# A change to a kernel

A Trainium2 kernel in raw Bass. Each change is traced through the code before it is run; then its result is given, and at the end why.

## The inputs

From the reference program:

~~~python
kernel_name = 'mk_gnn_resnorm_d4_gnn_r32_19a5b2'
~~~

The reference program's inputs, by name, type and shape:

~~~text
x: float32 [50000, 96]
src: int32 [25000]
dst: int32 [25000]
edge_attr_32: float32 [25000, 32]
L0_gnn_W1: float32 [96, 96]
L0_gnn_b1: float32 [96]
L0_gnn_W2: float32 [96, 96]
L0_gnn_b2: float32 [96]
L2_gnn_W1_msg: float32 [96, 96]
L2_gnn_W1_edge: float32 [32, 96]
L2_gnn_W1_root: float32 [96, 96]
L2_gnn_b1: float32 [96]
L2_gnn_W2_msg: float32 [96, 96]
L2_gnn_W2_edge: float32 [32, 96]
L2_gnn_W2_root: float32 [96, 96]
L2_gnn_b2: float32 [96]
L3_gnn_w2: float32 [2, 96, 96]
L3_gnn_b2: float32 [96]
L3_gnn_w3: float32 [3, 96, 96]
L3_gnn_b3: float32 [96]
L3_gnn_w4: float32 [4, 96, 96]
L3_gnn_b4: float32 [96]
L3_gnn_attn_w: float32 [288, 3]
L3_gnn_attn_b: float32 [3]
L3_gnn_fus_w: float32 [288, 96]
L3_gnn_fus_b: float32 [96]
L3_gnn_bn_gamma: float32 [96]
L3_gnn_bn_beta: float32 [96]
~~~

## The kernel

This version passes the check below. Parts that the changes do not touch are left out, as marked.

~~~python
import concourse.bass as bass
from concourse import mybir
from contextlib import ExitStack
F32 = mybir.dt.float32
F16 = mybir.dt.float16
BF16 = mybir.dt.bfloat16
I32 = mybir.dt.int32
U8 = mybir.dt.uint8
ALU = mybir.AluOpType
ACT = mybir.ActivationFunctionType
AX = mybir.AxisListType
N, E, C, DE = 50000, 25000, 96, 32
P = 128
Q = 4
GRP = P * Q
GROUPS = -(-E // GRP)
TILES = -(-N // GRP)
EP, NP = GROUPS * GRP, TILES * GRP
R = 7
# ... lines 20 to 25 stand in the diff
KEEP = 1.0 - ALPHA
EPS = 1e-5
BIG = 3.0e38
FAR = 1 << 17
IDX = GROUPS * Q
def build(nc, t):
    ctx = ExitStack()
    with ctx:
        sb = lambda n, s, d=F32: ctx.enter_context(nc.sbuf_tensor(n, s, d))
        pb = lambda n: ctx.enter_context(nc.psum_tensor(n, [P, 512], F32))
        sem = lambda n: ctx.enter_context(nc.semaphore(n))
        dram = lambda n, s: nc.dram_tensor(n, s, F32, kind="Internal").ap()
        aug = dram("aug", (NP, TW))
        hop_tab = dram("hop_tab", (NP + 2 * EP, C))
        x2_tab = dram("x2_tab", (NP, C))
        c1_tab = dram("c1_tab", (NP, C))
        x3_tab = dram("x3_tab", (NP, C))
        u3_tab = dram("u3_tab", (NP, C))
# ... lines 44 to 50 stand in the diff
        keep = sb("keep", [P, EP], U8)
        src_i = sb("src_i", [P, IDX], I32)
        dst_i = sb("dst_i", [P, IDX], I32)
        put_i = sb("put_i", [P, IDX], I32)
        hop_i = [sb("hopa_i", [P, IDX], I32), sb("hopb_i", [P, IDX], I32)]
        q_i = sb("q_i", [P, IDX], I32)
        sd_in = sb("sd_in", [P, IDX])
        w_hop = sb("w_hop", [P, IDX])
        w_out = sb("w_out", [P, IDX])
# ... lines 60 to 62 left out
        G = sb("G", [P, R, Q * TW])
        sc = sb("sc", [P, 3, GRP])
        eps_col = sb("eps_col", [P, 1])
        tmp = sb("tmp", [P, 2, QC])
# ... lines 67 to 70 left out
        def carve(at, cols, parts=P):
# ... lines 72 to 74 left out
        ps = ctx.enter_context(nc.psum_tensor("ps", [P, 8, 512], F32))
        bank = [ps[:, b, :] for b in range(8)]
        pin, pout, pmm = bank[0:3], bank[3:6], bank[6:8]
# ... lines 78 to 81 left out
        put = [sem(f"put{j}") for j in range(R)]
# ... lines 83 to 87 left out
        scanned = sem("scanned")
        tout = sem("tout")
        done = sem("done")
        freed = sem("freed")
        keeps = sem("keeps")
        pool_turn = sem("pool_turn")
        wr = [sem(f"wr{j}") for j in range(R)]
        ld = [sem(f"ld{j}") for j in range(R)]
        st = [sem(f"st{j}") for j in range(R)]
        def ge(eng, s, v):
            if isinstance(v, int) and v <= 0:
                return
            eng.wait_ge(s, v)
# ... lines 101 to 103 left out
            def step(self, ins):
                ins.then_inc(self.s, 1)
                self.n += 1
                self.eng.wait_ge(self.s, self.at + self.n)
# ... lines 108 to 112 left out
        def loop(eng, n, body, name=None, steps=0, first=True):
            at = chain_at[name] if name else 0
# ... lines 115 to 128 left out
        def barrier(eng, name):
            k = barriers["n"].get(name, 0) + 1
            barriers["n"][name] = k
            eng.drain().then_inc(bar, 1)
            eng.wait_ge(bar, 5 * k)
        S3, GAP3 = [0, 1, 0, 1, 0, 1, 2], [3, 3, 2, 2, 2, 2, 7]
        S2, GAP2 = [0, 1, 0, 1, 0, 1, 0], [1, 3, 2, 2, 2, 2, 2]
        def rows(tab, i, j, base=0, w=None):
            part = tab[bass.ds(i * (R * GRP) + (j * GRP + base), GRP), :]
            if w is not None:
                part = part[:, w[0]:w[1]]
            return part.rearrange("(p q) c -> p q c", p=P)
        def at(i, j, w, n=None, off=0):
            return bass.ds(i * (R * w) + (j * w + off), n or w)
        def v3(ap, w=C):
            return ap.rearrange("p (q c) -> p q c", c=w)
        def spread(ap):
            return ap.unsqueeze(2).to_broadcast([P, Q, C])
        SUM0, DSTS, HOP1, HOP2, HOPL, MAX1, MAX2, CHEB1, CHEB2, CHEB3 = 0, 1, 2, 3, 17, 18, 19, 20, 21, 22
        ROUNDS = (HOPL - HOP2) // 2
        def scans(k):
            return k if isinstance(k, int) and k <= DSTS else k - 1
        SCATTERS = (SUM0, HOPL, MAX1, MAX2, CHEB3)
# ... lines 152 to 156 left out
        def pipeline(eng, n, stages, name=None, steps=0, peel=True):
            top = max(lag for lag, _ in stages)
            base = chain_at[name] if name else 0
            per = steps
# ... lines 161 to 191 left out
        LD, LD_ALL = bases([("keep", 1, GI), ("gin", 2, TI), ("appnp", 2, TI), ("max1", 1, GI), ("conv1", 2, TI),
                            ("max2", 1, GI), ("conv2", 3, TI), ("cheb3", 1, GI), ("attend", 2, TI), ("norm", 2, TI)])
        ST, ST_ALL = bases([("gin", 2, TI), ("appnp", 1, TI), ("conv1", 1, TI), ("conv2", 2, TI), ("attend", 1, TI),
                            ("norm", 1, TI)])
        WR, WR_ALL = bases([("hops", 1, GI * HOPS), ("cheb1", 2, GI), ("cheb2", 2, GI)])
        PUT, PUT_ALL = bases([(k, Q, GI) for k in SCATTERS])
        def ring(start, cols, n=R, parts=P):
            return [carve(start + s * cols, cols, parts) for s in range(n)], start + n * cols
# ... lines 200 to 231 left out
        late0 = o
        d_x, o = ring(o, QC)
        d_z, o = ring(o, QC)
        d_w, o = ring(o, QC)
        d_t, o = ring(o, GRP, 3)
        d_y, o = ring(o, QC)
        d_s, o = ring(o, 4 * Q)
# ... lines 239 to 268 stand in the diff
            "gin": "summed turned copied mixed1 relued mixed2 used centred squared reduced rooted final",
# ... lines 270 to 283 stand in the diff
        block = ctx.enter_context(nc.Block())
        @block.sync
        def _(sp):
            sp.dma_start(src_i[:, :], t["src"].rearrange("(t p q) -> p t q", p=P, q=Q)).then_inc(setup_ld, 16)
            sp.dma_start(dst_i[:, :], t["dst"][1:EP + 1].rearrange("(t p q) -> p t q", p=P, q=Q)).then_inc(setup_ld, 16)
            sp.dma_start(put_i[:, :], t["dst"][2:EP + 2].rearrange("(t p q) -> p t q", p=P, q=Q)).then_inc(setup_ld, 16)
# ... lines 290 to 293 left out
            def load_dst(i, j, ch):
                ge(sp, keeps, cnt(i, j) - R + 1)
                sp.dma_start(keep_ld[j].bitcast(I32)[0:C, :], t["dst"][bass.ds(i * (R * GRP) + j * GRP, GRP + 1)].partition_broadcast(C)).then_inc(ld[j], 16)
# ... lines 297 to 304 left out
            def dense(ph, loads, stores, per=1):
                def load(i, j, ch):
                    ge(sp, dsem[ph, "used"], per * (cnt(i, j) - R + 1))
                    for dst, src, w in loads:
                        sp.dma_start(v3(dst[j], w), rows(src, i, j)).then_inc(ld[j], 16)
                def store(i, j, ch):
                    ge(sp, dsem[ph, "final"], cnt(i, j) + 1)
                    for src, dst, w in stores:
                        sp.dma_start(rows(dst, i, j), v3(src[j], w)).then_inc(st[j], 16)
                pipeline(sp, TI, [(0, load), (R, store)])
                for j in range(R):
                    sp.wait_ge(st[j], ST[ph] + 16 * len(stores) * TI)
                barrier(sp, "sp")
            dense("gin", [(gin_x, t["x"], C), (gin_z, agg_tab, C)], [(gin_o, hop_tab, C), (gin_a, aug, TW)])
            barrier(sp, "sp")
            def hop_store(k, h, parity):
# ... lines 321 to 329 left out
                sp.sem_inc(table_written, 1)
# ... lines 331 to 336 left out
            sp.dma_start(out_sc_[0], sc_keep_dram).then_inc(one["prep_ld"], 16)
            for n in range(2):
                sp.dma_start(w_mix[n][0:C, :], t[f"conv{n}_msg"]).then_inc(one["prep_ld"], 16)
                sp.dma_start(w_mix[n][C:P, :], t[f"conv{n}_edge"]).then_inc(one["prep_ld"], 16)
                sp.dma_start(w_root[n][0:C, :], t[f"conv{n}_root"]).then_inc(one["prep_ld"], 16)
                sp.dma_start(w_root[n][C:C + 1, :], t[f"conv{n}_b"].rearrange("(o c) -> o c", o=1)).then_inc(one["prep_ld"], 16)
            dense("appnp", [(d_x, hop_tab, C), (d_z, agg_tab, C)], [(d_o, x2_tab, C)])
            for n, (k, ph) in enumerate(((MAX1, "max1"), (MAX2, "max2"))):
# ... lines 345 to 351 stand in the diff
                    sp.wait_ge(one["cleared"], 2)
                pipeline(sp, GI, [(0, load_edges)])
                sp.wait_ge(one["zeroed"], 16 * (TILES + 2 + GROUPS))
                barrier(sp, "sp")
                if n == 0:
# ... lines 357 to 362 stand in the diff
                    sp.dma_start(rows(p_slot, i, j, w=(n * C, n * C + C)), v3(cheb_a[j])).then_inc(wr[j], 16)
                    sp.dma_start(rows(q_tab[n], i, j), v3(cheb_b[j])).then_inc(wr[j], 16)
                with sp.Fori(0, GI) as i:
                    for j in range(R):
                        store_cheb(i, j, None)
                for j in range(R):
# ... lines 369 to 386 stand in the diff
        def _(pl):
            ch = straight(pl, "pool")
            ch.step(nc.gpsimd.memset(ident[:, :], 0.0))
            ch.step(nc.gpsimd.affine_select(out=ident[:, :], in_=ident[:, :], compare_op=ALU.not_equal, fill=1.0,
# ... lines 391 to 397 left out
            pl.sem_inc(one["idents"], 1)
            end_straight(ch, "pool")
            def gather(k, table, w):
                def f(i, j, ch=None):
                    pl.wait_ge(staged, k * GROUPS + cnt(i, j) + 1)
                    pl.sem_inc(pool_turn, 1)
                    for q in range(Q):
                        pl.indirect_dma_start(G[:, j, q * w:q * w + w], None, table,
                                              bass.IndirectOffsetOnAxis(ap=get_st[:, j, q:q + 1], axis=0)).then_inc(got[j], 16)
                return f
            def scatter(k, table, w, src):
                def f(i, j, ch=None):
                    if isinstance(k, int) and k == SUM0:
                        pl.wait_ge(one["zeroed"], 16 * TILES)
# ... lines 412 to 418 stand in the diff
                    for q in range(Q):
                        pl.indirect_dma_start(table, bass.IndirectOffsetOnAxis(ap=put_st[:, j, q:q + 1], axis=0),
                                              src[j][:, q * w:q * w + w], None, bounds_check=NP - 1, oob_is_err=False).then_inc(put[j], 16)
                return f
            def scatter_pass(k, table, w, to, tw, src):
                pipeline(pl, GI, [(0, gather(k, table, w)), (R, scatter(k, to, tw, src))])
                for j in range(R):
                    pl.wait_ge(put[j], PUT[k] + 64 * GI)
                barrier(pl, "pool")
# ... lines 428 to 433 left out
            barrier(pl, "pool")
            barrier(pl, "pool")
            gather_pass(DSTS, aug, TW)
            barrier(pl, "pool")
            gather_pass(HOP1, aug, TW)
            barrier(pl, "pool")
# ... lines 440 to 442 left out
            scatter_pass(HOPL, hop_tab, C, agg_tab, C, out_rows)
            barrier(pl, "pool")
            scatter_pass(MAX1, x2_tab, C, agg_tab, C, out_rows)
# ... lines 446 to 463 stand in the diff
                        pe.wait_ge(before, g + 1)
                    ge(pe, got[j], 64 * (k * GI + i + 1))
# ... lines 466 to 484 stand in the diff
                pe.wait_ge(one["hot"], cnt(i, j) + 1)
                for q in range(Q):
                    row = onehot[q].bitcast(F16).rearrange("p (k n) -> p k n", k=2)
                    for k in range(2):
                        first = isinstance(i, int) and i == 0 and j == 0 and q == 0
                        last = nc.tensor.matmul(pmm[k][0:TILES, :], row[:, k, GRP:GRP + TILES], row[:, k, 0:GRP],
                                                start=first, stop=False, skip_group_check=True)
                last.then_inc(one["histed"], 1)
# ... lines 493 to 503 left out
            for n, d in enumerate((6, 7, 8)):
                for q in range(Q):
                    last = nc.tensor.transpose(bank[3 + n][:, q * TILES:(q + 1) * TILES], deg[d][0:TILES, q::Q], ident[0:TILES, 0:TILES])
            last.then_inc(one["step_pe"], 1)
            barrier(pe, "pe")
            def dturn(ph, src, ready, w=C, k=0):
                def f(i, j, ch):
                    if ready is None:
                        pe.wait_ge(ld[j], LD[ph] + 16 * nload[ph] * (i + 1))
                    else:
                        pe.wait_ge(dsem[ph, ready], cnt(i, j) + 1)
                    ge(pe, dsem[ph, "copied"], cnt(i, j) - GAP3[j] + 1)
                    for q in range(Q):
                        last = nc.tensor.transpose(pin[S3[j]][0:C, q * P:(q + 1) * P], src[j][:, q * C:q * C + C], ident[:, :])
                    last.then_inc(dsem[ph, "turned"], 1)
                return f
            def product(ph, lhs, weights, ready):
                def f(i, j, ch):
                    pe.wait_ge(dsem[ph, ready], cnt(i, j) + 1)
                    ge(pe, dsem[ph, "used"], cnt(i, j) - GAP2[j] + 1)
                    for q in range(Q):
                        last = nc.tensor.matmul(pmm[S2[j]][:, q * C:q * C + C], lhs[S3[j]][0:C + 1, q * P:(q + 1) * P], weights[0:C + 1, :],
                                                start=True, stop=True)
                    last.then_inc(dsem[ph, "mixed2"], 1)
# ... lines 528 to 537 left out
            def scan_pass(k, before=None):
                a, b = turn(k, before=before), turn_back(k)
                with pe.Fori(0, GI) as i:
                    for j in range(R):
                        a(i, j)
                        b(i, j)
# ... lines 544 to 551 left out
            pe.wait_ge(one["prep_ld"], 16 * 10)
            for n, (k, ph) in enumerate(((MAX1, "max1"), (MAX2, "max2"))):
                def mix(i, j, ch):
                    g = n * GROUPS + cnt(i, j)
                    pe.wait_ge(moved, GROUPS + g + 1)
                    pe.wait_ge(ld[j], LD[ph] + 16 * (i + 1))
                    ge(pe, scanned, scans(k) * GROUPS + cnt(i, j) - GAP2[j] + 1)
                    nc.tensor.matmul(pmm[S2[j]][0:C, :], w_mix[n], mix_r[S3[j]][:, :], start=True, stop=True).then_inc(mixed, 1)
                pipeline(pe, GI, [(0, turn(k, extra="max")), (0, mix), (0, turn_back(k))])
                barrier(pe, "pe")
# ... lines 562 to 570 stand in the diff
                    rows_out = C + 1 if kk == 0 else C
                    lhs = wh[0][0:C, (filt_at[n] + m) * (C + 1):(filt_at[n] + m) * (C + 1) + rows_out]
                    nc.tensor.matmul(bank[kk][0:rows_out, col:col + C], lhs, fus[0][0:C, n * C:(n + 1) * C],
                                     start=True, stop=True, skip_group_check=True)
            for kk in range(4):
                who = [n for n, (filt, _) in enumerate(FEATS) if kk in filt]
                rows_out = C + 1 if kk == 0 else C
                for x, n in enumerate(who):
                    s0 = (filt_at[n] + kk) * (C + 1)
                    last = nc.tensor.matmul(bank[4 + kk][0:rows_out, 0:3], wh[0][0:C, s0:s0 + rows_out], att[0][0:C, n * 3:n * 3 + 3],
# ... lines 581 to 613 stand in the diff
                last = nc.tensor.matmul(bank[0][:, n * C:(n + 1) * C], bn_wide[n][0:C, :], ident[0:C, 0:C], start=True, stop=True)
            last.then_inc(one["step_pe"], 1)
            barrier(pe, "pe")
            barrier(pe, "pe")
        @block.scalar
        def _(act):
            def stage(k, idx):
                def f(i, j, ch=None):
                    ge(act, taken, k * GROUPS + cnt(i, j) - R + 1)
                    nc.scalar.copy(get_st[:, j, :], idx[:, at(i, j, Q)]).then_inc(staged, 1)
                return f
            def finish(k, evacuate=True):
                def f(i, j, ch=None):
                    ge(act, put[j], PUT[k] + 64 * i)
                    nc.scalar.copy(put_st[:, j, :], put_i[:, at(i, j, Q)]).then_inc(put_ready, 1)
                    if evacuate:
                        act.wait_ge(tout, scans(k) * GROUPS + cnt(i, j) + 1)
                        nc.scalar.copy(out_r[:, j, :], pout[S3[j]][:, 0:QC]).then_inc(freed, 1)
                return f
# ... lines 633 to 649 left out
            def copied(ph, dst):
                def f(i, j, ch):
                    act.wait_ge(dsem[ph, "turned"], cnt(i, j) + 1)
                    ge(act, dsem[ph, "mixed1" if ph == "gin" else "mixed2"], cnt(i, j) - GAP3[j] + 1)
                    nc.scalar.copy(dst[S3[j]][0:C, :], pin[S3[j]][0:C, :]).then_inc(dsem[ph, "copied"], 1)
                return f
            def squares(ph, src, sq):
                def f(i, j, ch):
                    act.wait_ge(dsem[ph, "centred"], cnt(i, j) + 1)
                    ge(act, dsem[ph, "reduced"], cnt(i, j) - GAP3[j] + 1)
                    nc.scalar.activation(sq[S3[j]], src[j], ACT.Square).then_inc(dsem[ph, "squared"], 1)
                return f
            def roots(ph, s):
                def f(i, j, ch):
                    act.wait_ge(dsem[ph, "reduced"], cnt(i, j) + 1)
                    nc.scalar.activation(s[j][:, 3 * Q:4 * Q], s[j][:, 2 * Q:3 * Q], ACT.Sqrt, bias=eps_col[:, :], scale=1.0 / C).then_inc(dsem[ph, "rooted"], 1)
# ... lines 666 to 685 left out
            for n, k in enumerate((MAX1, MAX2)):
                pipeline(act, GI, [(0, stage(k, src_i)), (R, finish(k))])
                barrier(act, "act")
                ph = f"conv{n + 1}"
# ... lines 690 to 712 stand in the diff
            barrier(act, "act")
            pipeline(act, TI, [(0, squares("norm", d_y, d_sq)), (1, roots("norm", d_s))])
            barrier(act, "act")
        @block.vector
        def _(dve):
# ... lines 718 to 741 left out
            def keep_flags(i, j, ch):
                dve.wait_ge(ld[j], LD["keep"] + 16 * (i + 1))
                row = keep_ld[j].bitcast(I32)
                V.tensor_tensor(keep[0:C, at(i, j, GRP)], row[0:C, 1:GRP + 1], row[0:C, 0:GRP], ALU.is_equal).then_inc(keeps, 1)
            def onehots(i, j, ch):
                ge(dve, one["histed"], cnt(i, j))
                for q in range(Q):
                    row = onehot[q].bitcast(F16).rearrange("p (k n) -> p k n", k=2)
                    for n in range(2):
# ... lines 751 to 764 stand in the diff
                    if isinstance(k, int) and k == SUM0:
                        dve.wait_ge(keeps, cnt(i, j) + 1)
                    ge(dve, tout, g - GAP3[j] + 1)
                    ge(dve, scanned, g)
                    V.tensor_tensor_scan(sc[0:C, S3[j], :], m, src, sc[0:C, S3[j - 1], GRP - 1:GRP], *ops).then_inc(scanned, 1)
                return f
# ... lines 771 to 797 left out
            for n in range(3):
                last = V.tensor_copy(node_sc[:, n, :].rearrange("p (t q) -> p q t", q=Q),
# ... lines 800 to 808 left out
                def f(i, j, ch):
                    dve.wait_ge(dsem[ph, "squared"], cnt(i, j) + 1)
                    V.tensor_reduce(s[j][:, 2 * Q:3 * Q], v3(sq[S3[j]]), AX.X, ALU.add).then_inc(dsem[ph, "reduced"], 1)
                return f
            def scaled(ph, y, s, ch, i, j, out, nst):
# ... lines 814 to 849 left out
            def hop(k, h, old, last=False):
                sc_f = scan(k)
# ... lines 852 to 901 left out
                def f(i, j, ch):
                    scaled(ph, d_y, d_s, ch, i, j, d_o, nst).then_inc(dsem[ph, "final"], 1)
# ... lines 904 to 916 left out
            for n, k in enumerate((MAX1, MAX2)):
# ... lines 918 to 925 left out
                def conv_res(i, j, ch):
                    dve.wait_ge(dsem[ph, "mixed2"], cnt(i, j) + 1)
                    dve.wait_ge(ld[j], LD[ph] + 16 * nload[ph] * (i + 1))
                    if n:
# ... lines 930 to 932 left out
                        V.tensor_tensor(a, a, d_w[j], ALU.add).then_inc(dsem[ph, "used"], 1)
                        dve.wait_ge(dsem[ph, "used"], cnt(i, j) + 1)
                        centre(ph, d_y, d_s, ch, j, None)
                    else:
                        V.tensor_tensor(d_y[j], pmm[S2[j]][:, 0:QC], d_z[j], ALU.add).then_inc(dsem[ph, "used"], 1)
                        dve.wait_ge(dsem[ph, "used"], cnt(i, j) + 1)
                        ge(dve, st[j], ST[ph] + 16 * i)
                        V.scalar_tensor_tensor(d_o[j], d_y[j], 0.01, d_y[j], ALU.mult, ALU.max).then_inc(dsem[ph, "final"], 1)
                def conv_out(i, j, ch):
                    ch.step(scaled(ph, d_y, d_s, ch, i, j, d_o, 2))
                    V.tensor_tensor(v3(d_u[j]), v3(d_o[j]), spread(out_sc_[0][:, at(i, j, Q)]), ALU.mult).then_inc(dsem[ph, "final"], 1)
                if n:
                    pipeline(dve, TI, [(1, conv_res), (2, reduce(ph, d_sq, d_s)), (3, conv_out)], "dve", steps=R * 6)
# ... lines 946 to 982 stand in the diff
            V.tensor_scalar(H(0, 1), W(0, 1), -1.0, None, ALU.mult)
            V.tensor_tensor(H(1, 0), W(1, 0), W(1, 2), ALU.subtract)
            V.tensor_scalar(H(1, 1), W(1, 1), -1.0, None, ALU.mult)
# ... lines 986 to 990 left out
            for n in range(3):
                c = filt_at[n] * (C + 1) + C
                last = V.tensor_copy(wh[0][0:C, c:c + 1], wb[0][0:C, n:n + 1])
            ch.step(last)
            dve.sem_inc(one["step_dve"], 1)
            dve.wait_ge(one["step_pe"], 3)
            for kk in range(4):
                kr = C + 1 if kk == 0 else C
                V.tensor_copy(w_feat[kk][0:kr, LOGIT:LOGIT + 3], bank[4 + kk][0:kr, 0:3])
# ... lines 1000 to 1036 stand in the diff
            ch.step(V.bn_stats(stats[0][0:C, (TILES - 1) * 6:TILES * 6], pmm[S2[R - 1]][0:C, :].rearrange("c (q p) -> c q p", q=Q)[:, :, 0:real]))
            end_straight(ch, "dve")
            barrier(dve, "dve")
            ch = straight(dve, "dve")
            b_ = bn[0][0:C, :]
            ch.step(V.bn_aggr(b_[:, 0:2], stats[0][0:C, :]))
            dve.sem_inc(one["step_dve"], 1)
# ... lines 1044 to 1067 left out
def kernel(**inp):
# ... lines 1069 to 1080 left out
    arrays = {
        "x": padded(a["x"], NP, 0),
        "src": padded(a["src"], EP, N),
        "dst": padded(a["dst"], EP + 1, N, front=(-1,)),
        "edge_t": np.ascontiguousarray(padded(a["edge_attr_32"], EP, 0).T),
        "gin_w1": a["L0_gnn_W1"], "gin_b1": a["L0_gnn_b1"], "gin_w2": a["L0_gnn_W2"], "gin_b2": a["L0_gnn_b2"],
# ... lines 1087 to 1095 stand in the diff
        for part, name in (("msg", "_msg"), ("edge", "_edge"), ("root", "_root")):
            arrays[f"conv{n}_{part}"] = a[f"L2_gnn_W{n + 1}{name}"]
        arrays[f"conv{n}_b"] = a[f"L2_gnn_b{n + 1}"]
    arrays = {k: np.ascontiguousarray(v) for k, v in arrays.items()}
# ... lines 1100 to 1108 left out
~~~

## The check

Each version is built for the chip and then run in the instruction-level simulator with its race detector on. The run must end, and the outputs must be finite and agree with the reference within bounds. A version can fail by a data race, a semaphore race, a deadlock, NaN or inf, wrong values, a read of memory that it has not written, or a refusal by the build. The simulator fills memory that was never written with NaN and refuses most reads of bytes that still belong to an earlier tile. The race detector takes semaphore waits and drains, with what follows from them, as order. Queue order serves between TensorE's matmuls and transposes, except in the row-tile case below; on another engine it does not order a compute instruction's write after an earlier compute instruction's read, whatever the distance. It also counts as data races, when nothing orders them, two engines on one PSUM bank and 32-partition quadrant, reads included; two matmuls from different row tiles of one tiling mode into one bank and quadrant; and two Pool instructions in which different Q7 cores both read or both write the same 16 partitions, the cores being counted from each operand's start partition. A wait on an engine's compute instruction covers its earlier compute instructions. Most reads of SBUF or PSUM bytes last written under another tensor's name are refused, padding included.

## Change 1, to the kernel above

~~~diff
--- before.py
+++ after.py
@@ -20,6 +20,7 @@
 GI, TI = GROUPS // R, TILES // R
 assert GI * R == GROUPS and TI * R == TILES
 QC = Q * C
+FW = 3 * C + 3
 TW = 100
 HOPS = 16
 ALPHA = 0.1
@@ -44,7 +45,7 @@
         agg_tab = dram("agg_tab", (NP, C))
         q_tab = [dram("q1_tab", (EP + GRP, C)), dram("q2_tab", (EP + GRP, C))]
         p_slot = dram("p_slot", (EP, 2 * C))
-        p_tab = dram("p_tab", (NP, 3 * C))
+        f_tab = dram("f_tab", (NP, FW))
         h_tab = dram("h_tab", (NP, C))
         sc_keep_dram = dram("out_sc_keep", (P, TILES * Q))
         ident = sb("ident", [P, P])
@@ -239,30 +240,33 @@
         d_sq, o = ring(o, QC, 3)
         d_o, o = ring(o, QC)
         d_u, o = ring(o, QC)
-        zeros2, _ = ring(late0, 2 * Q * 3 * C, 1)
+        zeros2, _ = ring(late0, 2 * Q * FW, 1)
         o = late0
-        w_feat, o = ring(o, 291, 4)
+        w_feat, o = ring(o, FW, 4)
+        bn, o = ring(o, 16, 1)
+        late1 = o
         cheb_a, o = ring(o, QC)
         cheb_b, o = ring(o, QC)
-        cheb_p, o = ring(o, 3 * QC)
-        o = late0 + 4 * 291
+        cheb_p, o = ring(o, 3 * QC, 3)
+        cheb_t, o = ring(o, GRP, 6)
+        cheb_f, o = ring(o, Q * FW)
+        o = late1
         a_x, o = ring(o, QC)
-        a_p, o = ring(o, 3 * QC)
-        a_t, o = ring(o, GRP, 12)
+        a_f, o = ring(o, Q * FW)
+        a_t, o = ring(o, GRP, 3)
         a_h, o = ring(o, QC)
         a_s, o = ring(o, 8 * Q)
         stats, o = ring(o, TILES * 6, 1)
-        fus_b, o = ring(o, C, 1)
-        bn, o = ring(o, 16, 1)
-        bn_wide, o = ring(o, P, 2)
+        assert o < late1 + 20000
+        bn_wide, o = ring(late1 + 20000, P, 2)
         bn_row, o = ring(o, 2 * C, 1)
-        o = late0 + 4 * 291
+        o = late1
         wt, o = ring(o, 9 * C, 1)
         wh, o = ring(o, 9 * (C + 1), 1)
         wb, o = ring(o, 3, 1)
         att, o = ring(o, 9, 1)
         fus, o = ring(o, 3 * C, 1)
-        att_b, o = ring(o, 3, 1)
+        att_b, o = ring(o, FW, 1)
         FEATS = [((0, 1), 195), ((0, 1, 2), 99), ((0, 1, 2, 3), 0)]
         LOGIT, WIDE, filt_at = C, [291, 291, 195, 99], [0, 2, 5]
         dsem = {(ph, n): sem(f"{ph}_{n}") for ph, ns in {
@@ -270,14 +274,21 @@
             "appnp": "used centred squared reduced rooted final",
             "conv1": "turned copied mixed2 used final",
             "conv2": "turned copied mixed2 used centred squared reduced rooted final",
-            "attend": "turned copied mixed2 topped raised used turned2 final",
+            "attend": "turned copied mixed2 topped raised summed scaled shared used turned2 final",
             "norm": "used centred squared reduced rooted final"}.items() for n in ns.split()}
         one = {n: sem(n) for n in "idents hot histed cleared puts zeroed step_pe step_dve step_act prep_ld ones_set".split()}
         table_written = sem("table_written")
+        fturned = sem("fturned")
+        fcopied = sem("fcopied")
+        fmixed = sem("fmixed")
+        thirds = sem("thirds")
+        fread = sem("fread")
         outdone = sem("outdone")
         put_ready = sem("put_ready")
         KU = {SUM0: 0, HOPL: 1, MAX1: 2, MAX2: 3, CHEB3: 4}
-        OUTD = {HOPL: 0, CHEB3: GROUPS}
+        OUTD = (HOPL, CHEB3)
+        FBANK, FGAP = [4, 5, 4], [1, 3, 2]
+        FCREDIT = 4 * 2
         nload = {"gin": 2, "conv1": 2, "conv2": 3}
         def cnt(i, j):
             return i * R + j
@@ -345,7 +356,7 @@
                 def load_edges(i, j, ch):
                     ge(sp, mixed, n * GROUPS + cnt(i, j) - GAP3[j] + 1)
                     if n == 0:
-                        part = p_tab[bass.ds(i * (2 * R * GRP) + 2 * j * GRP, 2 * GRP), :].rearrange("(p q) c -> p (q c)", p=P)
+                        part = f_tab[bass.ds(i * (2 * R * GRP) + 2 * j * GRP, 2 * GRP), :].rearrange("(p q) c -> p (q c)", p=P)
                         sp.dma_start(part, zeros2[0]).then_inc(one["zeroed"], 16)
                     sp.dma_start(mix_r[S3[j]][C:P, :], t["edge_t"][:, bass.ds(i * (R * GRP) + j * GRP, GRP)]).then_inc(ld[j], 16)
                 if n == 0:
@@ -357,6 +368,13 @@
                     dense("conv1", [(d_x, x2_tab, C), (d_z, agg_tab, C)], [(d_o, c1_tab, C)])
                 else:
                     dense("conv2", [(d_x, c1_tab, C), (d_z, agg_tab, C), (d_w, x2_tab, C)], [(d_o, x3_tab, C), (d_u, u3_tab, C)])
+            for dst, src in ((wt[0][0:C, :], t["cheb_w"]), (wb[0][0:C, :], t["cheb_b"]), (att[0][0:C, :], t["att_w"]),
+                             (att_b[0][C:C + 1, :], t["att_b"].rearrange("(o c) -> o c", o=1)),
+                             (fus[0][0:C, :], t["fus_w"]),
+                             (bn[0][0:C, 4:5], t["bn_g"].rearrange("(c o) -> c o", o=1)),
+                             (bn[0][0:C, 5:6], t["bn_b"].rearrange("(c o) -> c o", o=1))):
+                sp.dma_start(dst, src).then_inc(one["prep_ld"], 16)
+            barrier(sp, "sp")
             for n, ph in enumerate(("cheb1", "cheb2")):
                 def store_cheb(i, j, ch):
                     sp.wait_ge(done, (HOPS - 1 + n) * GROUPS + cnt(i, j) + 1)
@@ -369,18 +387,11 @@
                     sp.wait_ge(wr[j], WR[ph] + 32 * GI)
                 barrier(sp, "sp")
             def load_p(i, j, ch):
-                sp.wait_ge(put[j], PUT[CHEB3] + 64 * i) if not (isinstance(i, int) and i == 0) else None
-                sp.dma_start(v3(cheb_p[j], 3 * C)[:, :, 0:2 * C], rows(p_slot, i, j)).then_inc(ld[j], 16)
+                ge(sp, fturned, 3 * (cnt(i, j) - GAP3[j] + 1))
+                sp.dma_start(v3(cheb_p[S3[j]], 3 * C)[:, :, 0:2 * C], rows(p_slot, i, j)).then_inc(ld[j], 16)
             pipeline(sp, GI, [(0, load_p)])
             barrier(sp, "sp")
-            for dst, src in ((wt[0][0:C, :], t["cheb_w"]), (wb[0][0:C, :], t["cheb_b"]), (att[0][0:C, :], t["att_w"]),
-                             (att_b[0][C:C + 1, :], t["att_b"].rearrange("(o c) -> o c", o=1)),
-                             (fus[0][0:C, :], t["fus_w"]), (fus_b[0][:, :], t["fus_b"].partition_broadcast(P)),
-                             (bn[0][0:C, 4:5], t["bn_g"].rearrange("(c o) -> c o", o=1)),
-                             (bn[0][0:C, 5:6], t["bn_b"].rearrange("(c o) -> c o", o=1))):
-                sp.dma_start(dst, src).then_inc(one["prep_ld"], 16)
-            barrier(sp, "sp")
-            dense("attend", [(a_x, x3_tab, C), (a_p, p_tab, 3 * C)], [(a_h, h_tab, C)], per=4)
+            dense("attend", [(a_x, x3_tab, C), (a_f, f_tab, FW)], [(a_h, h_tab, C)])
             barrier(sp, "sp")
             dense("norm", [(d_x, x3_tab, C), (d_z, h_tab, C)], [(d_o, t["out"], C)])
         @block.gpsimd
@@ -412,7 +423,7 @@
                     pl.wait_ge(put_ready, KU[k] * GROUPS + cnt(i, j) + 1)
                     pl.sem_inc(pool_turn, 1)
                     if k in OUTD:
-                        pl.wait_ge(outdone, OUTD[k] + cnt(i, j) + 1)
+                        pl.wait_ge(*((outdone, cnt(i, j) + 1) if k == HOPL else (fread, 4 * cnt(i, j) + 4)))
                     else:
                         pl.wait_ge(freed, scans(k) * GROUPS + cnt(i, j) + 1)
                     pl.sem_inc(pool_turn, 1)
@@ -446,18 +457,19 @@
             barrier(pl, "pool")
             scatter_pass(MAX2, c1_tab, C, agg_tab, C, out_rows)
             barrier(pl, "pool")
+            barrier(pl, "pool")
             gather_pass(CHEB1, u3_tab, C)
             barrier(pl, "pool")
             gather_pass(CHEB2, q_tab[0], C)
             barrier(pl, "pool")
-            scatter_pass(CHEB3, q_tab[1], C, p_tab, 3 * C, cheb_p)
-            barrier(pl, "pool")
+            scatter_pass(CHEB3, q_tab[1], C, f_tab, FW, cheb_f)
             barrier(pl, "pool")
             barrier(pl, "pool")
             barrier(pl, "pool")
         @block.tensor
         def _(pe):
-            def turn(k, extra=None, before=None):
+            def turn(k, extra=None, before=None, ring_=(pin, S3, GAP3)):
+                banks, S, GAP = ring_
                 def f(i, j, ch=None):
                     g = cnt(i, j)
                     if before is not None:
@@ -466,19 +478,20 @@
                     if extra == "max":
                         ge(pe, moved, (k - MAX1 + 1) * GROUPS + g - GAP3[j] + 1)
                     else:
-                        ge(pe, scanned, scans(k) * GROUPS + g - GAP3[j] + 1)
+                        ge(pe, scanned, scans(k) * GROUPS + g - GAP[j] + 1)
                     w = TW if before is not None else C
                     for q in range(Q):
-                        last = nc.tensor.transpose(pin[S3[j]][0:C, q::Q], G[:, j, q * w:q * w + C], ident[:, :])
+                        last = nc.tensor.transpose(banks[S[j]][0:C, q::Q], G[:, j, q * w:q * w + C], ident[:, :])
                     last.then_inc(taken, 1)
                 return f
-            def turn_back(k):
+            def turn_back(k, ring_=(pout, S3, GAP3)):
+                banks, S, GAP = ring_
                 def f(i, j, ch=None):
                     g = scans(k) * GROUPS + cnt(i, j)
                     pe.wait_ge(scanned, g + 1)
-                    ge(pe, freed, g - GAP3[j] + 1)
+                    ge(pe, freed, g - GAP[j] + 1)
                     for q in range(Q):
-                        last = nc.tensor.transpose(pout[S3[j]][:, q * C:q * C + C], sc[0:C, S3[j], q::Q], ident[0:C, 0:C])
+                        last = nc.tensor.transpose(banks[S[j]][:, q * C:q * C + C], sc[0:C, S3[j], q::Q], ident[0:C, 0:C])
                     last.then_inc(tout, 1)
                 return f
             def hist(i, j, ch):
@@ -562,9 +575,6 @@
                 ph = f"conv{n + 1}"
                 pipeline(pe, TI, [(0, dturn(ph, d_x, None)), (1, product(ph, d_t, w_root[n], "copied"))])
                 barrier(pe, "pe")
-            for k in (CHEB1, CHEB2, CHEB3):
-                scan_pass(k)
-                barrier(pe, "pe")
             pe.wait_ge(one["step_dve"], 4)
             for n, (filt, col) in enumerate(FEATS):
                 for m, kk in enumerate(filt):
@@ -581,33 +591,55 @@
                                             start=(x == 0), stop=(x == len(who) - 1))
             last.then_inc(one["step_pe"], 1)
             barrier(pe, "pe")
-            def a_turn(kk):
-                def f(i, j, ch):
-                    if kk == 0:
-                        pe.wait_ge(ld[j], LD["attend"] + 32 * (i + 1))
-                    ge(pe, dsem["attend", "copied"], 4 * cnt(i, j) + kk - 1)
+            for k in (CHEB1, CHEB2):
+                scan_pass(k)
+                barrier(pe, "pe")
+            def f_turn(i, j, ch):
+                for n in range(3):
+                    x = 3 * cnt(i, j) + n
+                    if n == 2:
+                        pe.wait_ge(thirds, cnt(i, j) + 1)
+                    elif n == 0:
+                        pe.wait_ge(ld[j], LD["cheb3"] + 16 * (i + 1))
+                    ge(pe, fcopied, x - FGAP[n] + 1)
                     for q in range(Q):
-                        s_ = a_x[j][:, q * C:q * C + C] if kk == 0 else a_p[j][:, q * 3 * C + (kk - 1) * C:q * 3 * C + kk * C]
-                        last = nc.tensor.transpose(bank[kk % 2][0:C, q * P:(q + 1) * P], s_, ident[:, :])
-                    last.then_inc(dsem["attend", "turned"], 1)
-                return f
+                        at_ = q * 3 * C + n * C
+                        last = nc.tensor.transpose(bank[FBANK[n]][0:C, q * P:(q + 1) * P],
+                                                   cheb_p[S3[j]][:, at_:at_ + C], ident[:, :])
+                    last.then_inc(fturned, 1)
+            def f_mix(i, j, ch):
+                pe.wait_ge(fcopied, 3 * cnt(i, j) + 3)
+                for q in range(Q):
+                    ge(pe, fread, 4 * cnt(i, j) + q - 1)
+                    for n in range(3):
+                        last = nc.tensor.matmul(bank[6 + q % 2][:, 0:WIDE[n + 1]], cheb_t[S2[j] * 3 + n][0:C, q * P:(q + 1) * P],
+                                                w_feat[n + 1][0:C, 0:WIDE[n + 1]], start=(n == 0), stop=(n == 2), skip_group_check=True)
+                    last.then_inc(fmixed, 1)
+            pe.sem_inc(fmixed, FCREDIT)
+            pipeline(pe, GI, [(0, turn(CHEB3, ring_=(bank[0:2], S2, GAP2))), (0, turn_back(CHEB3, ring_=(bank[2:4], S2, GAP2))),
+                              (1, f_turn), (1, f_mix)])
+            barrier(pe, "pe")
+            def a_turn(i, j, ch):
+                pe.wait_ge(ld[j], LD["attend"] + 32 * (i + 1))
+                ge(pe, dsem["attend", "copied"], cnt(i, j) - GAP2[j] + 1)
+                for q in range(Q):
+                    last = nc.tensor.transpose(bank[S2[j]][0:C, q * P:(q + 1) * P], a_x[j][:, q * C:q * C + C], ident[:, :])
+                last.then_inc(dsem["attend", "turned"], 1)
             def a_mix(i, j, ch):
                 pe.wait_ge(one["ones_set"], 3)
-                pe.wait_ge(dsem["attend", "copied"], 4 * cnt(i, j) + 4)
+                pe.wait_ge(dsem["attend", "copied"], cnt(i, j) + 1)
+                ge(pe, dsem["attend", "summed"], cnt(i, j))
                 for q in range(Q):
-                    ge(pe, dsem["attend", "used"], 4 * cnt(i, j) + q - 3)
-                    for kk in range(4):
-                        kr = C + 1 if kk == 0 else C
-                        last = nc.tensor.matmul(bank[2 + q][:, 0:WIDE[kk]], a_t[S3[j] * 4 + kk][0:kr, q * P:(q + 1) * P], w_feat[kk][0:kr, 0:WIDE[kk]],
-                                                start=(kk == 0), stop=(kk == 3), skip_group_check=True)
-                    last.then_inc(dsem["attend", "mixed2"], 1)
+                    last = nc.tensor.matmul(bank[2 + q][:, 0:FW], a_t[S3[j]][0:C + 1, q * P:(q + 1) * P], w_feat[0][0:C + 1, :],
+                                            start=True, stop=True)
+                last.then_inc(dsem["attend", "mixed2"], 1)
             def a_back(i, j, ch):
-                pe.wait_ge(dsem["attend", "used"], 4 * cnt(i, j) + 4)
+                pe.wait_ge(dsem["attend", "used"], cnt(i, j) + 1)
                 ge(pe, dsem["attend", "final"], cnt(i, j) - GAP2[j] + 1)
                 for q in range(Q):
                     last = nc.tensor.transpose(pmm[S2[j]][0:C, q * P:(q + 1) * P], a_h[j][:, q * C:q * C + C], ident[:, :])
                 last.then_inc(dsem["attend", "turned2"], 1)
-            pipeline(pe, TI, [(0, a_turn(0)), (0, a_turn(1)), (0, a_turn(2)), (0, a_turn(3)), (0, a_mix), (1, a_back)])
+            pipeline(pe, TI, [(0, a_turn), (1, a_mix), (2, a_back)])
             barrier(pe, "pe")
             pe.wait_ge(one["step_dve"], 6)
             for n in range(2):
@@ -690,23 +722,33 @@
                 tail = [(2, squares(ph, d_y, d_sq)), (3, roots(ph, d_s))] if n else []
                 pipeline(act, TI, [(0, copied(ph, d_t))] + tail)
                 barrier(act, "act")
+            barrier(act, "act")
             stage_pass(CHEB1, src_i)
             barrier(act, "act")
             stage_pass(CHEB2, q_i)
             barrier(act, "act")
-            pipeline(act, GI, [(0, stage(CHEB3, q_i)), (R, finish(CHEB3, evacuate=False))])
-            barrier(act, "act")
-            barrier(act, "act")
-            def a_copied(kk):
-                def f(i, j, ch):
-                    act.wait_ge(dsem["attend", "turned"], 4 * cnt(i, j) + kk + 1)
-                    ge(act, dsem["attend", "mixed2"], 4 * (cnt(i, j) - GAP3[j] + 1))
-                    nc.scalar.copy(a_t[S3[j] * 4 + kk][0:C, :], bank[kk % 2][0:C, :]).then_inc(dsem["attend", "copied"], 1)
-                return f
+            def f_copied(i, j, ch):
+                for n in range(3):
+                    act.wait_ge(fturned, 3 * cnt(i, j) + n + 1)
+                    act.wait_ge(fmixed, FCREDIT + 4 * (cnt(i, j) - GAP2[j] + 1))
+                    nc.scalar.copy(cheb_t[S2[j] * 3 + n][0:C, :], bank[FBANK[n]][0:C, :]).then_inc(fcopied, 1)
+            pipeline(act, GI, [(0, stage(CHEB3, q_i)), (R, finish(CHEB3, evacuate=False)), (R - 1, f_copied)])
+            barrier(act, "act")
+            def a_copied(i, j, ch):
+                act.wait_ge(dsem["attend", "turned"], cnt(i, j) + 1)
+                ge(act, dsem["attend", "mixed2"], cnt(i, j) - GAP3[j] + 1)
+                nc.scalar.copy(a_t[S3[j]][0:C, :], bank[S2[j]][0:C, :]).then_inc(dsem["attend", "copied"], 1)
+            def a_scaled(i, j, ch):
+                act.wait_ge(dsem["attend", "scaled"], cnt(i, j) + 1)
+                ge(act, st[j], ST["attend"] + 16 * i)
+                for q in range(Q):
+                    e = a_s[j][:, Q + 3 * q + 2:Q + 3 * q + 3]
+                    ins = nc.scalar.activation(a_h[j][:, q * C:q * C + C], a_f[j][:, q * FW:q * FW + C], ACT.Copy, scale=e)
+                ins.then_inc(dsem["attend", "shared"], 1)
             def a_exp(i, j, ch):
                 act.wait_ge(dsem["attend", "topped"], cnt(i, j) + 1)
                 nc.scalar.activation(a_s[j][:, Q:4 * Q], a_s[j][:, Q:4 * Q], ACT.Exp).then_inc(dsem["attend", "raised"], 1)
-            pipeline(act, TI, [(0, a_copied(kk)) for kk in range(4)] + [(1, a_exp)])
+            pipeline(act, TI, [(0, a_copied), (1, a_exp), (1, a_scaled)])
             barrier(act, "act")
             act.wait_ge(one["step_dve"], 5)
             nc.scalar.activation(bn[0][0:C, 2:3], bn[0][0:C, 1:2], ACT.Sqrt, bias=eps_col[0:C, :]).then_inc(one["step_act"], 1)
@@ -751,14 +793,12 @@
                         V.tensor_scalar(row[:, n, 0:GRP], iota_lo[0].bitcast(F16), lo_hi[:, 2 * n, at(i, j, Q, 1, q)], None, ALU.is_equal)
                         last = V.tensor_scalar(row[:, n, GRP:GRP + P], iota_hi[0].bitcast(F16), lo_hi[:, 2 * n + 1, at(i, j, Q, 1, q)], None, ALU.is_equal)
                 last.then_inc(one["hot"], 1)
-            def scan(k, data=None, mask=None, op=None):
-                data = data or [b[0:C, :] for b in pin]
-                slot = S3
+            def scan(k, mask=None, banks=pin, S=S3):
                 def f(i, j, ch=None):
                     g = scans(k) * GROUPS + cnt(i, j)
                     if mask is None:
                         dve.wait_ge(taken, k * GROUPS + cnt(i, j) + 1)
-                        src, m, ops = pin[S3[j]][0:C, :], keep[0:C, at(i, j, GRP)], (ALU.mult, ALU.add)
+                        src, m, ops = banks[S[j]][0:C, :], keep[0:C, at(i, j, GRP)], (ALU.mult, ALU.add)
                     else:
                         dve.wait_ge(mixed, (k - MAX1) * GROUPS + cnt(i, j) + 1)
                         src, m, ops = pmm[S2[j]][0:C, :], mask[0:C, at(i, j, GRP)], (ALU.add, ALU.max)
@@ -946,37 +986,8 @@
                 else:
                     pipeline(dve, TI, [(1, conv_res)])
                 barrier(dve, "dve")
-            for n, k in enumerate((CHEB1, CHEB2)):
-                sc_f = scan(k)
-                def cheb(i, j, ch):
-                    g = scans(k) * GROUPS + cnt(i, j)
-                    sc_f(i, j)
-                    dve.wait_ge(tout, g + 1)
-                    ge(dve, wr[j], WR["cheb1" if n == 0 else "cheb2"] + 32 * i)
-                    w = spread(w_out[:, at(i, j, Q)])
-                    V.tensor_tensor(v3(cheb_a[j]), v3(pout[S3[j]][:, 0:QC]), w, ALU.mult).then_inc(freed, 1)
-                    dve.wait_ge(freed, g + 1)
-                    V.tensor_tensor(v3(cheb_b[j]), v3(cheb_a[j]), w, ALU.mult).then_inc(done, 1)
-                with dve.Fori(0, GI) as i:
-                    for j in range(R):
-                        cheb(i, j, None)
-                barrier(dve, "dve")
-            sc_l = scan(CHEB3)
-            def cheb_last(i, j, ch):
-                g = scans(CHEB3) * GROUPS + cnt(i, j)
-                sc_l(i, j)
-                dve.wait_ge(tout, g + 1)
-                a, b = tmp[:, j % 2, :], v3(cheb_p[j], 3 * C)
-                V.tensor_tensor(v3(a), v3(pout[S3[j]][:, 0:QC]), spread(w_out[:, at(i, j, Q)]), ALU.mult).then_inc(freed, 1)
-                dve.wait_ge(freed, g + 1)
-                dve.wait_ge(ld[j], LD["cheb3"] + 16 * (i + 1))
-                V.scalar_tensor_tensor(b[:, :, 2 * C:3 * C], v3(a), -2.0, b[:, :, 0:C], ALU.mult, ALU.add).then_inc(outdone, 1)
-            with dve.Fori(0, GI) as i:
-                for j in range(R):
-                    cheb_last(i, j, None)
-            barrier(dve, "dve")
             ch = straight(dve, "dve")
-            dve.wait_ge(one["prep_ld"], 16 * 18)
+            dve.wait_ge(one["prep_ld"], 16 * 17)
             W = lambda n, m: wt[0][0:C, (filt_at[n] + m) * C:(filt_at[n] + m + 1) * C]
             H = lambda n, m: wh[0][0:C, (filt_at[n] + m) * (C + 1):(filt_at[n] + m) * (C + 1) + C]
             V.tensor_copy(H(0, 0), W(0, 0))
@@ -1000,37 +1011,73 @@
                 V.tensor_copy(w_feat[kk][0:kr, 0:C], bank[kk][0:kr, 0:C])
                 if WIDE[kk] > C + 3:
                     ch.step(V.tensor_copy(w_feat[kk][0:kr, C + 3:WIDE[kk]], bank[kk][0:kr, C + 3:WIDE[kk]]))
-            ch.step(V.tensor_tensor(w_feat[0][C:C + 1, LOGIT:LOGIT + 3], w_feat[0][C:C + 1, LOGIT:LOGIT + 3], att_b[0][C:C + 1, :], ALU.add))
+            ch.step(V.tensor_tensor(w_feat[0][C:C + 1, :], w_feat[0][C:C + 1, :], att_b[0][C:C + 1, :], ALU.add))
             end_straight(ch, "dve")
             barrier(dve, "dve")
+            for n, k in enumerate((CHEB1, CHEB2)):
+                sc_f = scan(k)
+                def cheb(i, j, ch):
+                    g = scans(k) * GROUPS + cnt(i, j)
+                    sc_f(i, j)
+                    dve.wait_ge(tout, g + 1)
+                    ge(dve, wr[j], WR["cheb1" if n == 0 else "cheb2"] + 32 * i)
+                    w = spread(w_out[:, at(i, j, Q)])
+                    V.tensor_tensor(v3(cheb_a[j]), v3(pout[S3[j]][:, 0:QC]), w, ALU.mult).then_inc(freed, 1)
+                    dve.wait_ge(freed, g + 1)
+                    V.tensor_tensor(v3(cheb_b[j]), v3(cheb_a[j]), w, ALU.mult).then_inc(done, 1)
+                with dve.Fori(0, GI) as i:
+                    for j in range(R):
+                        cheb(i, j, None)
+                barrier(dve, "dve")
+            def cheb_last(i, j, ch):
+                g = scans(CHEB3) * GROUPS + cnt(i, j)
+                dve.wait_ge(tout, g + 1)
+                a, b = tmp[:, j % 2, :], v3(cheb_p[S3[j]], 3 * C)
+                V.tensor_tensor(v3(a), v3(bank[2 + S2[j]][:, 0:QC]), spread(w_out[:, at(i, j, Q)]), ALU.mult).then_inc(freed, 1)
+                dve.wait_ge(freed, g + 1)
+                dve.wait_ge(ld[j], LD["cheb3"] + 16 * (i + 1))
+                V.scalar_tensor_tensor(b[:, :, 2 * C:3 * C], v3(a), -2.0, b[:, :, 0:C], ALU.mult, ALU.add).then_inc(thirds, 1)
+            def f_rows(i, j, ch):
+                dve.wait_ge(put_ready, KU[CHEB3] * GROUPS + cnt(i, j) + 1)
+                for q in range(Q):
+                    dve.wait_ge(fmixed, FCREDIT + 4 * cnt(i, j) + q + 1)
+                    V.tensor_copy(cheb_f[j][:, q * FW:(q + 1) * FW], bank[6 + q % 2][:, 0:FW]).then_inc(fread, 1)
+            pipeline(dve, GI, [(0, scan(CHEB3, banks=bank[0:2], S=S2)), (0, cheb_last), (1, f_rows)])
+            barrier(dve, "dve")
             for s_ in range(3):
-                V.memset(a_t[s_ * 4][C:C + 1, :], 1.0).then_inc(one["ones_set"], 1)
+                V.memset(a_t[s_][C:C + 1, :], 1.0).then_inc(one["ones_set"], 1)
             wide = ps[:, 2:2 + Q, :]
-            def a_soft(i, j, ch):
-                dve.wait_ge(dsem["attend", "mixed2"], 4 * cnt(i, j) + 4)
-                s_ = a_s[j]
-                logit = wide[:, :, LOGIT:LOGIT + 3]
+            def a_sum(i, j, ch):
+                dve.wait_ge(dsem["attend", "mixed2"], cnt(i, j) + 1)
+                s_, f_ = a_s[j], v3(a_f[j], FW)
+                logit = f_[:, :, LOGIT:LOGIT + 3]
                 e3 = s_[:, Q:4 * Q].rearrange("p (q k) -> p q k", k=3)
+                V.tensor_tensor(f_, wide[:, :, 0:FW], f_, ALU.add).then_inc(dsem["attend", "summed"], 1)
+                dve.wait_ge(dsem["attend", "summed"], cnt(i, j) + 1)
                 ch.step(V.tensor_reduce(s_[:, 0:Q], logit, AX.X, ALU.max))
                 V.tensor_tensor(e3, logit, s_[:, 0:Q].unsqueeze(2).to_broadcast([P, Q, 3]), ALU.subtract).then_inc(dsem["attend", "topped"], 1)
+            def a_soft(i, j, ch):
+                s_ = a_s[j]
+                e3 = s_[:, Q:4 * Q].rearrange("p (q k) -> p q k", k=3)
                 dve.wait_ge(dsem["attend", "raised"], cnt(i, j) + 1)
                 ch.step(V.tensor_reduce(s_[:, 4 * Q:5 * Q], e3, AX.X, ALU.add))
                 ch.step(V.reciprocal(s_[:, 4 * Q:5 * Q], s_[:, 4 * Q:5 * Q]))
-                ch.step(V.tensor_tensor(e3, e3, s_[:, 4 * Q:5 * Q].unsqueeze(2).to_broadcast([P, Q, 3]), ALU.mult))
-                ge(dve, st[j], ST["attend"] + 16 * i)
-                for n in (2, 1, 0):
+                V.tensor_tensor(e3, e3, s_[:, 4 * Q:5 * Q].unsqueeze(2).to_broadcast([P, Q, 3]), ALU.mult).then_inc(dsem["attend", "scaled"], 1)
+            def a_fuse(i, j, ch):
+                dve.wait_ge(dsem["attend", "shared"], cnt(i, j) + 1)
+                f_ = v3(a_f[j], FW)
+                for n in (1, 0):
                     col = FEATS[n][1]
                     for q in range(Q):
-                        h = a_h[j][:, q * C:q * C + C]
-                        ins = V.scalar_tensor_tensor(h, wide[:, q, col:col + C], e3[:, q, n:n + 1], fus_b[0][:, :] if n == 2 else h, ALU.mult, ALU.add)
-                        if n == 0:
-                            ins.then_inc(dsem["attend", "used"], 1)
-                        elif q == Q - 1:
-                            ch.step(ins)
+                        h, e = a_h[j][:, q * C:q * C + C], a_s[j][:, Q + 3 * q + n:Q + 3 * q + n + 1]
+                        ins = V.scalar_tensor_tensor(h, f_[:, q, col:col + C], e, h, ALU.mult, ALU.add)
+                    if n:
+                        ch.step(ins)
+                ins.then_inc(dsem["attend", "used"], 1)
             def a_stats(i, j, ch):
                 dve.wait_ge(dsem["attend", "turned2"], cnt(i, j) + 1)
                 V.bn_stats(stats[0][0:C, at(i, j, 6)], pmm[S2[j]][0:C, :]).then_inc(dsem["attend", "final"], 1)
-            pipeline(dve, TI, [(0, a_soft), (1, a_stats)], "dve", steps=R * 6)
+            pipeline(dve, TI, [(1, a_sum), (2, a_soft), (3, a_fuse), (4, a_stats)], "dve", steps=R * 4)
             ch = straight(dve, "dve")
             real = (N - (TILES - 1) * GRP) // Q
             dve.wait_ge(dsem["attend", "final"], TILES)
@@ -1087,9 +1134,9 @@
         "cheb_w": np.concatenate([w.T for n in (2, 3, 4) for w in a[f"L3_gnn_w{n}"]], axis=1),
         "cheb_b": np.stack([a[f"L3_gnn_b{n}"] for n in (2, 3, 4)], axis=1),
         "att_w": a["L3_gnn_attn_w"].reshape(3, C, 3).transpose(1, 0, 2).reshape(C, 9),
-        "att_b": a["L3_gnn_attn_b"],
+        "att_b": np.concatenate([a["L3_gnn_fus_b"], a["L3_gnn_attn_b"], a["L3_gnn_fus_b"], a["L3_gnn_fus_b"]]),
         "fus_w": a["L3_gnn_fus_w"].reshape(3, C, C).transpose(1, 0, 2).reshape(C, 3 * C),
-        "fus_b": a["L3_gnn_fus_b"], "bn_g": a["L3_gnn_bn_gamma"], "bn_b": a["L3_gnn_bn_beta"],
+        "bn_g": a["L3_gnn_bn_gamma"], "bn_b": a["L3_gnn_bn_beta"],
     }
     arrays["dst"][-1] = N + 1
     for n in range(2):
~~~

### Trace

1. Hunks, in diff order.
 - Constants: `FW = 3*C+3 = 291`; `p_tab` (288 wide) becomes `f_tab` (291 wide).
 - Carving: `zeros2`, `w_feat`, `bn`, `late1`, `cheb_p` (3 slots), `cheb_t` (6), `cheb_f`, `a_f`, `a_t` (3), `bn_wide` at `late1 + 20000`, `att_b` widened, `fus_b` gone.
 - Semaphores: `summed scaled shared`, `fturned fcopied fmixed thirds fread`, `FCREDIT = 8`.
 - SP: zeroing of `f_tab`, prep loads moved before the Chebyshev passes, `load_p` paced by `fturned`, attend loads `a_f`.
 - Pool: CHEB3 scatters `cheb_f`, gated by `fread`.
 - PE: banks 0-1 turn, 2-3 turn back, 4-5 `f_turn`, 6-7 `f_mix`; attend has lags 0, 1, 2.
 - ACT: `f_copied`, `a_scaled`; attend has lags 0, 1, 1.
 - DVE: prep moved up; `cheb_last`, `f_rows`; attend has lags 1, 2, 3, 4.
 - Host: `att_b` concatenated.

2. Sizes. GROUPS = 49, TILES = 98, R = 7, GI = 7, TI = 14. Attend from `late1`: 2688 + 8148 + 1536 + 2688 + 224 + 588 = 15872, under 20000, so the assert holds. The end is late0 + 1164 + 16 + 20000 + 256 + 192 = late0 + 21628 words; before it was late0 + 1164 + 20956 = late0 + 22120. The new carve is smaller. The Chebyshev carve reaches late1 + 20052, within that end.

3. Does `zeros2` still cover the table? A chunk is 1024 rows, 8 per partition, 8·291 = 2328 = `2 * Q * FW`; 49 chunks are 50176 = NP rows. The memset of `zeros2` is left out.

4. Prep count: 10 earlier DMAs plus 7 make 17, which matches `16 * 17`. Barriers: every engine gains one before CHEB1 and loses one after CHEB3, so the counts agree.

5. Are biases right? `att_b` is fus (0:96), attn (96:99), fus (99:195), fus (195:291). The softmax weights sum to 1, so adding the fusion bias to each block gives it once. `WIDE[1:]` = 291, 195, 99 fits `FEATS`. The values hold.

6. CHEB3 banks. `f_turn` uses bank 4 at n = 0 and 2, bank 5 at n = 1. At x = 3 (n = 0) the wait is `fcopied >= 3`, so x = 2 on bank 4 has been read; at x = 4 it is 2; at x = 5 it is 4, covering x = 3. `f_mix` at y = 4g + q waits `fread >= y - 1`, covering y - 2 on the same bank. `fmixed` begins with credit 8; `f_copied` at item 1 waits 8 + 4·(1-3+1) = 4, at item 7 waits 8 + 4·7 = 36, the end of item 6's products on `cheb_t` slot 0. These close.

7. `cheb_p` slots: `load_p` at item 7 (slot 0, gap 3) waits `fturned >= 15`, which is item 4 fully turned. `cheb_last` writes the last third only after `ld[j]`, so the same wait reaches it. `cheb_f` reuse: `f_rows` waits `put_ready`, which `finish` raises after `put[j]`. The scatter waits `fread >= 4g + 4`.

8. Can CHEB3 lock? `f_rows(g)` needs `finish(g)` at ACT turn g+7. That turn needs `stage(g+7)`, hence `taken` through item g, and `f_copied(g)` in the turn before. `f_copied(g)` needs `f_turn(g)`, at PE turn g+1 behind `turn_back(g+1)`, which needs `scan(g+1)`, behind `f_rows(g-1)`. The chain goes only to smaller items, so no cycle appears.

9. Attend slots. `a_f` is loaded after `used`; `a_turn` waits both loads, and DVE reaches them through `turned`, `copied`, `mixed2`. `a_h` is rewritten only after `st[j]`. `a_mix` waits `summed >= cnt`, so banks 2-5 have been read. The step count is 1 + 2 + 1 = 4 per item, matching `R * 4`.

10. Can the attend stages advance? The body of `pipeline` is left out, but `(lag, stage)` and its other uses (`(0, load), (R, store)`) show that at turn t a stage with lag L runs item t - L. Taking list order within a turn:
 - PE turn 0: `a_turn(0)`; turn 1: `a_turn(1)`, `a_mix(0)`; turn 2: `a_turn(2)`, `a_mix(1)`, `a_back(0)`; turn 3: `a_turn(3)`, `a_mix(2)`, `a_back(1)`.
 - DVE turn 1: `a_sum(0)`; turn 2: `a_sum(1)`, `a_soft(0)`; turn 3: `a_sum(2)`, `a_soft(1)`, `a_fuse(0)`.

11. Following the waits by value. `a_mix(0)` and `a_mix(1)` bring `mixed2` to 2; `a_mix(1)` needs `summed >= 1`, given by `a_sum(0)`. `a_back(0)` then waits `dsem["attend", "used"] >= 1`. The only increment of attend `used` is in `a_fuse`, and `a_fuse(0)` stands in DVE turn 3. Ahead of it is `a_sum(2)`, which begins `dve.wait_ge(dsem["attend", "mixed2"], cnt(i, j) + 1)`, that is 3. The third `mixed2` comes from `a_mix(2)`, which PE issues after `a_back(0)`. So `a_back(0)` needs `a_fuse(0)`, which is behind `a_sum(2)`, which needs `a_mix(2)`, which is behind `a_back(0)`. That is a cycle.

12. Does another order within a turn break it? With the deepest lag first, PE turn 2 is `a_back(0)`, `a_mix(1)`, `a_turn(2)`, and DVE turn 2 ends in `a_sum(1)`, which needs `mixed2 >= 2`, so `a_mix(1)`. `a_fuse(0)` is in DVE turn 3, behind `a_sum(1)`. The cycle stays, one item shorter. PE's stage that waits trails `a_mix` by one item, while DVE's `a_fuse` trails `a_sum` by two. The removed code had `used` raised in `a_soft` at lag 0, so `a_back` at lag 1 was safe there.

13. Does an instruction queue help? The Trainium skill's PSUM page says MATMULs start and complete in program order and the VectorE queue is strict FIFO; neither a transpose nor its wait is passed by a later matmul. ACT cannot free it: it owns `copied`, `raised` and `shared`, not `used` or `mixed2`.

14. `a_scaled(0)` on ACT is served: `a_soft(0)` needs `a_sum(1)` ahead of it, so `a_mix(1)`, which runs in list order. Its operands are SBUF with a `[P, 1]` scale, a form the ScalarE page allows.

15. Weighing: the CHEB3 rewrite closes at each buffer and count, and no race was found before attend. The attend cycle is met at item 0 on every schedule and under either stage order. The forecast is that PE stops at `a_back(0)` and DVE at an `a_sum` ahead of `a_fuse(0)`, with the run never ending.

Verdict before the run: it deadlocks (chance of passing: 5 in 100).

### Result

The version deadlocked.

~~~text
DeadlockException: Deadlock detected!
simulate(): machine quiescent with 25 timeline(s) still parked — deadlock:
  core 0 I-11729: parked on SemWait { wait: SyncWait { sync_type: semaphore, id: 189, ant_name: Some("attend_scaled"), wait_mode: sem_ge_imm, wait_value: Some(2), wait_reg: None }, receive_overhead_ns: 4 }
  core 0 I-17270: parked on SemWait { wait: SyncWait { sync_type: semaphore, id: 185, ant_name: Some("attend_mixed2"), wait_mode: sem_ge_imm, wait_value: Some(3), wait_reg: None }, receive_overhead_ns: 7 }
  core 0 I-18342: parked on SemWait { wait: SyncWait { sync_type: semaphore, id: 191, ant_name: Some("attend_used"), wait_mode: sem_ge_reg, wait_value: None, wait_reg: Some("SP_tmp_2138") }, receive_overhead_ns: 0 }
[cut]
~~~

## Trying a fix

Step 11 found it. `attend_mixed2` >= 3 is `a_sum(2)`; `attend_scaled` >= 2 is `a_scaled(1)`, needing `a_soft(1)` behind it. `a_back` must trail `a_mix` by the two items by which `a_fuse` trails `a_sum`; lag 3 supplies that without reordering DVE.

~~~diff
--- before.py
+++ after.py
@@ -640,5 +640,5 @@
                     last = nc.tensor.transpose(pmm[S2[j]][0:C, q * P:(q + 1) * P], a_h[j][:, q * C:q * C + C], ident[:, :])
                 last.then_inc(dsem["attend", "turned2"], 1)
-            pipeline(pe, TI, [(0, a_turn), (1, a_mix), (2, a_back)])
+            pipeline(pe, TI, [(0, a_turn), (1, a_mix), (3, a_back)])
             barrier(pe, "pe")
             pe.wait_ge(one["step_dve"], 6)
~~~

At PE turn 3 `a_mix(2)` now precedes `a_back(0)`, so `a_sum(2)`, `a_soft(1)` and `a_fuse(0)` can run. `a_stats` at lag 4 still finds its item turned one turn earlier, and the `final` wait at gap 1 asks for `a_stats` of that item. No ring, bank or step count changes, and `a_h` stays guarded by `st`. What remains is a race or wrong value in the attend or norm phases that the deadlock hid. Chance of passing: 87 in 100.

The patched version passed the check.

The pass confirms that with `a_back` at lag 3 the attend phase ends without a deadlock or a reported race; the patched version was not run on a chip. The patch cures the fault with one lag, adds no wait and keeps every part of the change. It gives up only the earlier place of `a_back` in PE's queue. One point in the reasoning for the patch needs correcting: at gap 1 the `final` wait asks for `a_stats` of the item before, not of the same item. `a_back(7)` waits for `final >= 7`, so for `a_stats(6)` in DVE turn 10; at lag 3 `a_back(7)` stands in PE turn 10 behind `a_mix(9)`, which is what `a_sum(9)` ahead of `a_stats(6)` needs. Moving only `a_fuse` to lag 2 on DVE would not be enough: it breaks the cycle at item 0, but `a_back(7)` in PE turn 9 would still wait for `a_stats(6)`, behind `a_sum(9)`, which needs `a_mix(9)` in PE turn 10. By the printed waits `a_stats` would have to move to lag 3 as well; no run tested either form.

## Why change 1 failed

The rule comes from the code: a stage may wait only for work that does not itself need something queued behind that stage. The earlier kernel kept to it, since `used` was raised in `a_soft` at lag 0 and `a_back` stood at lag 1. A chip would hang too: `used` can never be raised.

The trace in hindsight. The forecast was right, for the right cause. Steps 10 and 11 decided it by setting out the turns and following `used` and `mixed2` by value.

Step 10 assumed list order within a turn, since the body of `pipeline` is left out. The value at which DVE parked on `mixed2` bears that out: two items had been mixed, whereas step 12's deepest-first variant would have stopped DVE one item earlier. The ACT wait parked on `scaled` also bears out step 14, which had `a_scaled(0)` served.

The Chebyshev stages closed in steps 6 to 8 were passed before attend began, and the patched version keeps them unchanged. The trace did not follow the wait of `a_back` on `final`, which with `a_back` at lag 2 closes a second cycle at item 7; the run stopped before it, and the same lag of 3 removes it. No further fault showed in the patched run.

To carry over. When stages of a software pipeline are split and given new lags on several engines, write out each engine's first turns and check, for every wait, that the raising stage is not queued behind a stage that needs something issued after that wait.
